# A change to a kernel

A Trainium2 kernel in Tile for eight cores. Each change is traced through the code before it is run; then its result is given, and at the end why.

## The inputs

From the reference program:

~~~python
kernel_name = 'mk_decoder_postln_d1_seqx_r4_ec7d72'
~~~

The reference program's inputs, by name, type and shape, before any split over the cores:

~~~text
x: bfloat16 [16, 256, 512]
ctx_2048: bfloat16 [16, 256, 512]
L0_attn_Wq: bfloat16 [512, 512]
L0_attn_bq: bfloat16 [512]
L0_attn_Bq: bfloat16 [16, 512]
L0_attn_Aq: bfloat16 [512, 16]
L0_attn_Wk: bfloat16 [512, 512]
L0_attn_bk: bfloat16 [512]
L0_attn_Bk: bfloat16 [16, 512]
L0_attn_Ak: bfloat16 [512, 16]
L0_attn_Wv: bfloat16 [512, 512]
L0_attn_bv: bfloat16 [512]
L0_attn_Bv: bfloat16 [16, 512]
L0_attn_Av: bfloat16 [512, 16]
L0_attn_Wo: bfloat16 [512, 512]
L0_attn_bo: bfloat16 [512]
L0_attn_Bo: bfloat16 [16, 512]
L0_attn_Ao: bfloat16 [512, 16]
L0_xattn_Wq: bfloat16 [256, 256]
L0_xattn_bq: bfloat16 [256]
L0_xattn_Wk: bfloat16 [256, 256]
L0_xattn_bk: bfloat16 [256]
L0_xattn_Wv: bfloat16 [256, 256]
L0_xattn_bv: bfloat16 [256]
L0_xattn_Wo: bfloat16 [256, 256]
L0_xattn_bo: bfloat16 [256]
L0_ffn_w_gating: bfloat16 [2, 512, 2048]
L0_ffn_w_linear: bfloat16 [2048, 512]
~~~

## The kernel

This version passes the check below.

~~~python
from collections import deque
import numpy as np
from concourse import mybir
AF = mybir.ActivationFunctionType
OP = mybir.AluOpType
AX = mybir.AxisListType
F32 = mybir.dt.float32
BF = mybir.dt.bfloat16
FH = mybir.dt.float16
I16 = mybir.dt.int16
CORES = ("core_a", "core_b", "hbm")
def input_shard_spec():
    return {
        "x": (CORES, None, None),
        "ctx_2048": (CORES, None, None),
        "L0_ffn_w_gating": (None, None, CORES),
        "L0_ffn_w_linear": (CORES, None),
    }
def _consts():
    c = np.zeros((128, 135), np.float32)
    c[:, 0:128] = np.eye(128)
    for p in range(128):
        if p % 32 == 0:
            c[p, 128] = 1.0
        c[p, 129 + (1 if p % 32 >= 16 else 0)] = 1.0
        if p < 64:
            c[p, 131 + p // 16] = 0.5
    return c
def kernel(tc, ins, outs):
    nc = tc.nc
    out = outs[0]
    P = 128
    SA_SCALE = 32.0 ** -0.5
    XA_SCALE = 0.25
    RNE_BF = 1.5 * 2.0 ** 27
    RNE_FH = 1.5 * 2.0 ** 30
    RNE_SUB = 1.5 * 2.0 ** 14
    SUB = 2.0 ** -6
    table = nc.inline_tensor(_consts(), name="ktable")
    with tc.sbuf_pool(name="per", bufs=1) as per, \
         tc.sbuf_pool(name="wk", bufs=2) as wk, \
         tc.psum_pool(name="pss", bufs=2) as pss, \
         tc.psum_pool(name="psm", bufs=4) as psm:
        wpool = tc.sbuf_pool(name="mid", bufs=1)
        wt = wpool.__enter__()
        def mtile(shape=(128, 512), dt=F32):
            return psm.tile(list(shape), dt, tag="m", name="m")
        xn = wk.tile([P, 4, 512], BF, tag="r2", name="xn")
        nc.sync.dma_start(out=xn[:], in_=ins["x"][:, :, :].flatten_outer_dims().rearrange("(c p) d -> p c d", p=P))
        tab = per.tile([P, 135], F32, name="tab")
        nc.scalar.dma_start(out=tab[:], in_=table[:])
        wn = {}
        an = wt.tile([P, 4, 64], BF, name="an")
        bmat = wt.tile([P, 512], BF, name="bmat")
        brow = wt.tile([8, P], BF, name="brow")
        brow2 = wt.tile([12, P], BF, name="brow2")
        amat = {n: wt.tile([P, 512], BF, name="am" + n) for n in "qkvo"}
        nc.vector.memset(bmat[64:128, :], 0.0)
        for n in "qkvo":
            nc.vector.memset(amat[n][64:128, :], 0.0)
        wqk = wk.tile([P, 2, 4, 512], BF, tag="big", name="wqk", bufs=4)
        wvo = wk.tile([P, 2, 4, 512], BF, tag="big", name="wvo", bufs=4)
        for i, n in enumerate("qkvo"):
            wn[n] = (wqk if i < 2 else wvo)[:, i % 2, :, :]
        def load_w(eng, n):
            eng.dma_start(out=wn[n], in_=ins["L0_attn_W" + n][:, :].rearrange("(c p) d -> p c d", p=P))
        def load_ab(eng, n):
            i = "qkvo".index(n)
            eng.dma_start(out=an[:, :, 16 * i:16 * i + 16], in_=ins["L0_attn_A" + n][:, :].rearrange("(p f) r -> p f r", p=P))
            eng.dma_start(out=bmat[16 * i:16 * i + 16, :], in_=ins["L0_attn_B" + n][:, :])
        def load_b(eng, tile, nm, r0, k):
            eng.dma_start(out=tile[r0:r0 + k, :], in_=ins[nm][:].rearrange("(c p) -> c p", p=P))
        load_w(nc.sync, "q")
        load_ab(nc.scalar, "q")
        load_w(nc.sync, "k")
        load_ab(nc.scalar, "k")
        load_ab(nc.gpsimd, "v")
        load_ab(nc.gpsimd, "o")
        load_b(nc.scalar, brow, "L0_attn_bq", 0, 4)
        load_b(nc.scalar, brow, "L0_attn_bk", 4, 4)
        load_w(nc.sync, "v")
        ctx = per.tile([P, 4, 512], BF, name="ctx")
        nc.sync.dma_start(out=ctx[:], in_=ins["ctx_2048"][:, :, :].flatten_outer_dims().rearrange("(c p) d -> p c d", p=P))
        xw = {}
        for i, n in enumerate("kvqo"):
            xw[n] = wt.tile([P, 2, 256], BF, name="xw" + n)
            nc.gpsimd.dma_start(out=xw[n][:], in_=ins["L0_xattn_W" + n][:, :].rearrange("(c p) d -> p c d", p=P))
        load_w(nc.sync, "o")
        for (nm, r0, k) in (("L0_xattn_bq", 0, 2), ("L0_xattn_bk", 2, 2), ("L0_xattn_bo", 4, 2), ("L0_xattn_bv", 6, 2), ("L0_attn_bv", 8, 4)):
            load_b(nc.sync, brow2, nm, r0, k)
        bob = per.tile([P, 512], BF, name="bob")
        nc.sync.dma_start(out=bob[:], in_=ins["L0_attn_bo"][:].partition_broadcast(P))
        fw = wk.tile([P, 3072], BF, tag="big", name="fw", bufs=4)
        for g in range(2):
            nc.sync.dma_start(
                out=fw[:, g * 1024:(g + 1) * 1024].rearrange("p (c h) -> p c h", c=4),
                in_=ins["L0_ffn_w_gating"][g, :, :].rearrange("(c p) h -> p c h", p=P))
        nc.sync.dma_start(out=fw[:, 2048:3072].rearrange("p (c f) -> p c f", c=2),
                          in_=ins["L0_ffn_w_linear"][:, :].rearrange("(c p) f -> p c f", p=P))
        idb = per.tile([P, P], BF, name="idb")
        nc.vector.tensor_copy(idb[:], tab[:, 0:128])
        idh = per.tile([P, P], FH, name="idh")
        nc.gpsimd.tensor_copy(idh[:], tab[:, 0:128])
        sel = per.tile([P, P], BF, name="sel")
        nc.gpsimd.tensor_copy(sel[:], tab[:, 128:129].to_broadcast([P, P]))
        mhalf = per.tile([P, 2], F32, name="mhalf")
        nc.gpsimd.memset(mhalf[:], -0.5)
        nmx = [per.tile([P, 2, 4, 32], BF, name=f"nmx{i}") for i in range(3)]
        for t in nmx:
            nc.gpsimd.memset(t[:], 0.0)
        xv = [per.tile([P, 4, 16, 17], FH, name=f"xv{b}") for b in range(2)]
        va = [wt.tile([P, 2, 16, 33], FH, name=f"sav{b}") for b in range(2)]
        for b in range(2):
            nc.gpsimd.memset(va[b][:, :, :, 32:33], 1.0)
            nc.gpsimd.memset(xv[b][:, :, :, 16:17], 1.0)
        wall = per.tile([P, 8, 3072], BF, name="wall")
        def quant_weights():
            for i in range(3):
                w = fw[:, i * 1024:(i + 1) * 1024]
                fa = wt.tile([P, 1024], BF, tag="sapT", name="fa", bufs=3)
                fb = wt.tile([P, 1024], BF, tag="sapT", name="fb", bufs=3)
                nc.vector.tensor_scalar(fa[:].bitcast(I16), w.bitcast(I16), RNE_BF, RNE_BF, OP.add, OP.subtract)
                nc.vector.tensor_scalar(w, w, -SUB, SUB, OP.max, OP.min)
                nc.vector.tensor_scalar(w, w, RNE_SUB, RNE_SUB, OP.add, OP.subtract)
                nc.vector.tensor_scalar(fb[:], fa[:], -SUB, SUB, OP.max, OP.min)
                nc.vector.tensor_tensor(fa[:], fa[:], fb[:], OP.subtract)
                nc.vector.tensor_tensor(w, w, fa[:], OP.add)
        xT = wt.tile([P, 4, 512], BF, name="xT")
        def x_transpose(b):
            for half in range(2):
                pt = mtile([P, 2, 2, P], BF)
                for d2 in range(2):
                    for c in range(2):
                        dc = half * 2 + d2
                        nc.tensor.transpose(pt[:, d2, c, :], xn[:, b * 2 + c, dc * P:(dc + 1) * P], idb[:])
                nc.vector.tensor_copy(xT[:, half * 2:half * 2 + 2, b * 256:(b + 1) * 256], pt[:].rearrange("p a c t -> p a (c t)"))
        weT = {}
        bcol = per.tile([P, 8], F32, name="bcol")
        bcol2 = per.tile([P, 12], F32, name="bcol2")
        def lora_prep():
            pa = mtile([64, 4, P], BF)
            for f in range(4):
                nc.tensor.transpose(pa[:, f, :], an[:, f, :], idb[:])
            for i, n in enumerate("qkvo"):
                nc.vector.tensor_scalar(amat[n][0:64, :].rearrange("r (p f) -> r f p", f=4), pa[:],
                                        tab[0:64, 131 + i:132 + i], None, OP.mult)
        def weff_dc(n, dc, eng):
            if n not in weT:
                weT[n] = wt.tile([P, 4, 512], FH, name="we" + n)
            pw = mtile()
            for oc in range(4):
                nc.tensor.matmul(pw[:, oc * P:(oc + 1) * P], lhsT=wn[n][:, oc, dc * P:(dc + 1) * P], rhs=idb[:],
                                 start=(oc == 0), stop=False, skip_group_check=True)
            nc.tensor.matmul(pw[:], lhsT=bmat[:, dc * P:(dc + 1) * P], rhs=amat[n][:], start=False, stop=True, skip_group_check=True)
            if eng == "v":
                nc.vector.tensor_copy(weT[n][:, dc, :], pw[:])
            else:
                nc.scalar.copy(weT[n][:, dc, :], pw[:])
        xwT = {}
        def xweff(n, eng):
            xwT[n] = per.tile([P, 2, 256], BF, name="xwT" + n)
            pt = mtile([P, 2, 2, P], BF)
            for cc in range(2):
                for oc in range(2):
                    nc.tensor.transpose(pt[:, cc, oc, :], xw[n][:, oc, cc * P:(cc + 1) * P], idb[:])
            src, dst = pt[:].rearrange("p a b c -> p a (b c)"), xwT[n][:]
            if eng == "v":
                nc.vector.tensor_copy(dst, src)
            else:
                nc.scalar.copy(dst, src)
        def ln_stats(r2):
            st = wk.tile([P, 2, 6], F32, tag="st", name="st")
            mv = wk.tile([P, 2, 2], F32, tag="mv", name="mv")
            for c in range(2):
                nc.vector.bn_stats(st[:, c, :], r2[:, c, :])
                nc.vector.bn_aggr(mv[:, c, :], st[:, c, :])
            rs = wk.tile([P, 2], F32, tag="rs", name="rs")
            ve = wk.tile([P, 2], F32, tag="ve", name="ve")
            nc.gpsimd.tensor_scalar(ve[:], mv[:, :, 1], 1e-5, 1.0, OP.add, OP.mult)
            nc.gpsimd.tensor_tensor(rs[:], ve[:], mhalf[:], OP.pow)
            return mv, rs
        x1h = [per.tile([P, 2, 512], FH, name=f"x1h_{b}") for b in range(2)]
        x2h = [per.tile([P, 2, 512], FH, name=f"x2h_{b}") for b in range(2)]
        xb = wt.tile([P, 4, 512], FH, name="xb")
        qT = [wt.tile([P, 4, 256], FH, name=f"saq{b}") for b in range(2)]
        kT = [wt.tile([P, 4, 256], FH, name=f"sak{b}") for b in range(2)]
        def sa_qk(b, i, mt2, eng):
            n, t = "qk"[i], (qT, kT)[i][b]
            tok = slice(b * 256, (b + 1) * 256)
            pq = mtile([P, 2, 256])
            for m in range(2):
                mt = mt2 * 2 + m
                for dc in range(4):
                    nc.tensor.matmul(pq[:, m, :], lhsT=weT[n][:, dc, mt * P:(mt + 1) * P], rhs=xT[:, dc, tok],
                                     start=(dc == 0), stop=(dc == 3), skip_group_check=True)
            if eng == "v":
                nc.vector.tensor_tensor(t[:, mt2 * 2:mt2 * 2 + 2, :], pq[:],
                                        bcol[:, i * 4 + mt2 * 2:i * 4 + mt2 * 2 + 2].unsqueeze(2).to_broadcast([P, 2, 256]), OP.add)
            else:
                for m in range(2):
                    mt = mt2 * 2 + m
                    nc.scalar.activation(t[:, mt, :], pq[:, m, :], AF.Identity, bias=bcol[:, i * 4 + mt:i * 4 + mt + 1])
        def sa_v(b, kc):
            pv = mtile()
            for dc in range(4):
                nc.tensor.matmul(pv[:], lhsT=xT[:, dc, b * 256 + kc * P:b * 256 + (kc + 1) * P], rhs=weT["v"][:, dc, :],
                                 start=(dc == 0), stop=(dc == 3))
            nc.scalar.copy(va[b][:, kc, :, 0:32], pv[:].rearrange("p (h e) -> p h e", e=32))
        def sa_max(i):
            k, j0 = i // 4, i % 4
            b, g = k // 4, k % 4
            ps = [mtile([P, 2, 256]) for _ in range(2)]
            for qc in range(2):
                for jj in range(2):
                    r = slice(32 * (j0 + jj), 32 * (j0 + jj) + 32)
                    nc.tensor.matmul(ps[jj][:, qc, :], lhsT=qT[b][r, g, qc * P:(qc + 1) * P], rhs=kT[b][r, g, :],
                                     start=True, stop=True, skip_group_check=True)
            for jj in range(2):
                nc.vector.tensor_reduce(nmx[k % 3][:, :, j0 + jj, 0], ps[jj][:], axis=AX.X, op=OP.max, negate=True)
        nmT = {}
        def sa_maxT(k):
            pn = mtile([P, 2, P], BF)
            for qc in range(2):
                nc.tensor.transpose(pn[:, qc, :], nmx[k % 3][:, qc, :, :].rearrange("p j g -> p (j g)"), idb[:])
            nmT[k] = wt.tile([P, 256], BF, tag="nmT", name="nmT", bufs=2)
            nc.vector.tensor_copy(nmT[k][:], pn[:].rearrange("p a b -> p (a b)"))
        pTs = {}
        def sa_exp(k, jp):
            b, g = k // 4, k % 4
            ps = pss.tile([P, 2, 2, 256], F32, tag="s", name="s2")
            for kc in range(2):
                for jj in range(2):
                    r = slice(32 * (jp * 2 + jj), 32 * (jp * 2 + jj) + 32)
                    nc.tensor.matmul(ps[:, jj, kc, :], lhsT=kT[b][r, g, kc * P:(kc + 1) * P], rhs=qT[b][r, g, :],
                                     start=True, stop=False, skip_group_check=True)
                for jj in range(2):
                    r = slice(32 * (jp * 2 + jj), 32 * (jp * 2 + jj) + 32)
                    nc.tensor.matmul(ps[:, jj, kc, :], lhsT=sel[r, :], rhs=nmT[k][r, :],
                                     start=False, stop=True, skip_group_check=True)
            pTs[k, jp] = wt.tile([P, 2, 2, 256], BF, tag="sapT", name="sapT", bufs=3)
            nc.scalar.activation(pTs[k, jp][:], ps[:], AF.Exp, scale=SA_SCALE)
        sapo = {}
        at = [wt.tile([P, 2, 512], FH, name=f"at{b}") for b in range(2)]
        def sa_pv(k, jp):
            b, g = k // 4, k % 4
            if jp == 0:
                sapo[k] = mtile([P, 2, 4, 33])
            po, pT = sapo[k], pTs.pop((k, jp))
            for jj in range(2):
                j = jp * 2 + jj
                for qc in range(2):
                    for kc in range(2):
                        nc.tensor.matmul(po[:, qc, j, :], lhsT=pT[:, jj, kc, qc * P:(qc + 1) * P], rhs=va[b][:, kc, g * 4 + j, :],
                                         start=(kc == 0), stop=(kc == 1), skip_group_check=True)
            if jp == 1:
                rec = wk.tile([P, 2, 4, 1], F32, tag="rec", name="rec")
                nc.vector.reciprocal(rec[:], po[:, :, :, 32:33])
                nc.vector.tensor_tensor(at[b][:, :, g * P:(g + 1) * P].rearrange("p q (j e) -> p q j e", e=32), po[:, :, :, 0:32],
                                        rec[:].to_broadcast([P, 2, 4, 32]), OP.mult)
        def sa_tail(b):
            aT = wt.tile([P, 4, 256], FH, tag="aT", name="aT", bufs=2)
            for half in range(2):
                pt = mtile([P, 2, 2, P], FH)
                for d2 in range(2):
                    for qc in range(2):
                        dc = half * 2 + d2
                        nc.tensor.transpose(pt[:, d2, qc, :], at[b][:, qc, dc * P:(dc + 1) * P], idh[:])
                nc.scalar.copy(aT[:, half * 2:half * 2 + 2, :], pt[:].rearrange("p a c t -> p a (c t)"))
                yield
            r2 = wk.tile([P, 2, 512], F32, tag="r2", name="r2")
            for qc in range(2):
                py = mtile()
                for dc in range(4):
                    nc.tensor.matmul(py[:], lhsT=aT[:, dc, qc * P:(qc + 1) * P], rhs=weT["o"][:, dc, :], start=(dc == 0), stop=(dc == 3))
                nc.vector.tensor_tensor(r2[:, qc, :], py[:], xb[:, b * 2 + qc, :], OP.add)
                yield
            mv, rs = ln_stats(r2)
            for qc in range(2):
                nc.vector.tensor_scalar(x1h[b][:, qc, :], r2[:, qc, :], mv[:, qc, 0:1], rs[:, qc:qc + 1], OP.subtract, OP.mult)
        xk = [per.tile([P, 2, 512], FH, name=f"xk{b}") for b in range(2)]
        def xattn_k(b, mt):
            pk = mtile()
            for cc_ in range(2):
                nc.tensor.matmul(pk[:], lhsT=xwT["k"][:, cc_, mt * P:(mt + 1) * P], rhs=ctx[:, b * 2 + cc_, :], start=(cc_ == 0), stop=(cc_ == 1))
            nc.scalar.activation(xk[b][:, mt, :], pk[:], AF.Identity, bias=bcol2[:, 2 + mt:3 + mt])
        def xattn_v(b, s2):
            pv = mtile([P, 2, 256])
            for s in range(2):
                sc = s2 * 2 + s
                for cc_ in range(2):
                    nc.tensor.matmul(pv[:, s, :], lhsT=ctx[:, b * 2 + cc_, sc * P:(sc + 1) * P], rhs=xwT["v"][:, cc_, :],
                                     start=(cc_ == 0), stop=(cc_ == 1), skip_group_check=True)
            nc.scalar.copy(xv[b][:, s2 * 2:s2 * 2 + 2, :, 0:16], pv[:].rearrange("p s (h e) -> p s h e", e=16))
        qmb = per.tile([P, 2, 2], F32, name="qmb")
        bo2 = per.tile([P, 2], F32, name="bo2")
        xq, oT, xpT, xpo = {}, {}, {}, {}
        def xattn_q(b):
            xq[b] = wk.tile([P, 2, 2, 512], FH, tag="xq", name="xq")
            oT[b] = wk.tile([P, 4, 256], FH, tag="oT", name="oT", bufs=2)
            for mt in range(2):
                pq = mtile()
                for cc_ in range(2):
                    nc.tensor.matmul(pq[:], lhsT=xwT["q"][:, cc_, mt * P:(mt + 1) * P], rhs=x1h[b][:, cc_, :], start=(cc_ == 0), stop=(cc_ == 1))
                for ab in range(2):
                    nc.vector.tensor_scalar(xq[b][:, mt, ab, :], pq[:], tab[:, 129 + ab:130 + ab], qmb[:, mt, ab:ab + 1], OP.mult, OP.add)
                yield
        def xa_scores(s):
            i, sc = s // 4, s % 4
            b, mt, ab, jp = i // 8, i // 4 % 2, i // 2 % 2, i % 2
            if sc == 0:
                xpT[i] = wk.tile([P, 4, 2, 512], BF, tag="big", name="xpT", bufs=4)
            ps = pss.tile([P, 2, 512], F32, tag="s", name="s3")
            for jj in range(2):
                j = jp * 2 + jj
                r = slice(32 * j, 32 * j + 32)
                nc.tensor.matmul(ps[:, jj, :], lhsT=xk[b][r, mt, sc * P:(sc + 1) * P], rhs=xq[b][r, mt, ab, :], start=True, stop=True)
            nc.scalar.activation(xpT[i][:, sc, :, :], ps[:], AF.Exp, scale=XA_SCALE)
        def xa_pv(s):
            i, t = s // 4, s % 4
            b, mt, ab, jp = i // 8, i // 4 % 2, i // 2 % 2, i % 2
            if jp == 0 and t == 0:
                xpo[i // 2] = mtile([P, 4, 4, 17])
            po = xpo[i // 2]
            for jj in range(2):
                j = jp * 2 + jj
                head = mt * 8 + j * 2 + ab
                for sc in range(4):
                    nc.tensor.matmul(po[:, t, j, :], lhsT=xpT[i][:, sc, jj, t * P:(t + 1) * P], rhs=xv[b][:, sc, head, :],
                                     start=(sc == 0), stop=(sc == 3), skip_group_check=True)
            if jp == 1 and t == 3:
                rec = wk.tile([P, 4, 4, 1], F32, tag="recx", name="recx")
                nc.vector.reciprocal(rec[:], po[:, :, :, 16:17])
                nc.vector.tensor_tensor(
                    oT[b][:, :, mt * P:(mt + 1) * P].rearrange("p t (j a e) -> p t j a e", a=2, e=16)[:, :, :, ab, :],
                    po[:, :, :, 0:16], rec[:].to_broadcast([P, 4, 4, 16]), OP.mult)
        x2qT = {}
        def xa_tail(b):
            oc_ = wk.tile([P, 2, 512], FH, tag="oc", name="oc", bufs=1)
            for cc_ in range(2):
                pt = mtile([P, 4, P], FH)
                for t in range(4):
                    nc.tensor.transpose(pt[:, t, :], oT[b][:, t, cc_ * P:(cc_ + 1) * P], idh[:])
                nc.vector.tensor_copy(oc_[:, cc_, :], pt[:].rearrange("p a b -> p (a b)"))
                yield
            r2 = wk.tile([P, 2, 512], F32, tag="r2", name="r2")
            for mt in range(2):
                py = mtile()
                for cc_ in range(2):
                    nc.tensor.matmul(py[:], lhsT=xwT["o"][:, cc_, mt * P:(mt + 1) * P], rhs=oc_[:, cc_, :], start=(cc_ == 0), stop=(cc_ == 1))
                nc.vector.scalar_tensor_tensor(r2[:, mt, :], py[:], bo2[:, mt:mt + 1], x1h[b][:, mt, :], OP.add, OP.add)
                yield
            mv, rs = ln_stats(r2)
            for c in range(2):
                nc.vector.tensor_scalar(x2h[b][:, c, :], r2[:, c, :], mv[:, c, 0:1], rs[:, c:c + 1], OP.subtract, OP.mult)
            x2q = wk.tile([P, 2, 512], FH, tag="x2q", name="x2q")
            nc.vector.tensor_scalar(x2q[:].bitcast(I16), x2h[b][:].bitcast(I16), RNE_FH, RNE_FH, OP.add, OP.subtract)
            x2qT[b] = x2q
        def x2_transpose(b, late):
            xT2 = late.tile([P, 4, 256], FH, tag="xT2", name="xT2", bufs=2)
            for half in range(2):
                pt = mtile([P, 2, 2, P], FH)
                for d2 in range(2):
                    for c in range(2):
                        dc = half * 2 + d2
                        nc.tensor.transpose(pt[:, d2, c, :], x2qT[b][:, c, dc * P:(dc + 1) * P], idh[:])
                nc.vector.tensor_copy(xT2[:, half * 2:half * 2 + 2, :], pt[:].rearrange("p a c t -> p a (c t)"))
                yield
            x2qT[b] = xT2
        res = per.tile([P, 2, 2, 512], BF, name="res")
        actq = {}
        def ffn_mm(b, r, g):
            pg = mtile([P, 2, 256])
            for c in range(2):
                for f in range(4):
                    off = g * 1024 + f * 256 + c * P
                    nc.tensor.matmul(pg[:, c, :], lhsT=wall[:, r, off:off + P], rhs=x2qT[b][:, f, :],
                                     start=(f == 0), stop=(f == 3), skip_group_check=True)
                    if f % 4 == 3:
                        yield None
            yield pg
        def ffn0_up(late):
            gr = late.tile([P, 16, 256], BF, name="gr")
            f1 = late.tile([P, 16, 256], BF, name="f1")
            for r in range(8):
                for g, dst in ((0, gr), (1, f1)):
                    for pg in ffn_mm(0, r, g):
                        if pg is None:
                            yield
                    nc.vector.tensor_copy(dst[:, r * 2:r * 2 + 2, :], pg[:])
            actq["gr"], actq["f1"] = gr, f1
        def ffn0_act(late):
            gr, f1 = actq["gr"], actq["f1"]
            act = late.tile([P, 16, 256], BF, tag="act", name="act", bufs=2)
            actq[0] = act
            for r in range(4):
                s = slice(r * 4, r * 4 + 4)
                nc.scalar.activation(gr[:, s, :], gr[:, s, :], AF.Gelu_apprx_tanh)
                nc.vector.tensor_tensor(f1[:, s, :], gr[:, s, :], f1[:, s, :], OP.mult)
                nc.vector.tensor_scalar(act[:, s, :].bitcast(I16), f1[:, s, :].bitcast(I16), RNE_BF, RNE_BF, OP.add, OP.subtract)
        def ffn_up(b, late):
            act = late.tile([P, 16, 256], BF, tag="act", name="act", bufs=2)
            actq[b] = act
            for r in range(8):
                for pg0 in ffn_mm(b, r, 0):
                    if pg0 is None:
                        yield
                ge = late.tile([P, 2, 256], BF, tag="ge", name="ge", bufs=2)
                nc.scalar.activation(ge[:], pg0[:], AF.Gelu_apprx_tanh)
                for pg1 in ffn_mm(b, r, 1):
                    if pg1 is None:
                        yield
                ar = late.tile([P, 2, 256], BF, tag="ar", name="ar", bufs=2)
                nc.vector.tensor_tensor(ar[:], pg1[:], ge[:], OP.mult)
                nc.vector.tensor_scalar(act[:, r * 2:r * 2 + 2, :].bitcast(I16), ar[:].bitcast(I16), RNE_BF, RNE_BF, OP.add, OP.subtract)
        def ffn_down(b, c):
            py = mtile()
            for hc in range(16):
                r, k = hc // 2, hc % 2
                nc.tensor.matmul(py[:], lhsT=actq[b][:, hc, c * P:(c + 1) * P], rhs=wall[:, r, 2048 + k * 512:2048 + (k + 1) * 512],
                                 start=(hc == 0), stop=(hc == 15))
                if hc % 2 == 1:
                    yield
            r2 = wk.tile([P, 512], F32, tag="r3", name="r3")
            nc.vector.tensor_tensor(r2[:], py[:], x2h[b][:, c, :], OP.add)
            st = wk.tile([P, 6], F32, tag="st3", name="st3")
            mv = wk.tile([P, 2], F32, tag="mv3", name="mv3")
            nc.vector.bn_stats(st[:], r2[:])
            nc.vector.bn_aggr(mv[:], st[:])
            rs = wk.tile([P, 1], F32, tag="rs3", name="rs3")
            nc.gpsimd.tensor_scalar(rs[:], mv[:, 1:2], 1e-5, 1.0, OP.add, OP.mult)
            nc.gpsimd.tensor_tensor(rs[:], rs[:], mhalf[:, 0:1], OP.pow)
            nc.vector.tensor_scalar(res[:, b, c, :], r2[:], mv[:, 0:1], rs[:], OP.subtract, OP.mult)
        def emit(b, c):
            every = wk.tile([P, 8, 512], BF, tag="big", name="every", bufs=4)
            with tc.collective(replica_groups=[list(range(8))], shared_outs=[every[:]], sems=1) as cc:
                (recv,) = cc.sems
                inc = cc.remote_dma_broadcast_einops(every[:], res[:, b, c, :], remote_sem=recv, repeat="R p f -> S p R f")
                cc.wait_inc(recv, inc, acquire=[every[:]])
            for h in range(2):
                eng = (nc.sync, nc.scalar)[h]
                eng.dma_start(out=out[:, c * P:(c + 1) * P, :].rearrange("(r b) p f -> b p r f", b=2)[b, :, h * 4:h * 4 + 4, :],
                              in_=every[:, h * 4:h * 4 + 4, :])
        fillers = deque()
        def fill(n=1):
            while n > 0 and fillers:
                try:
                    next(fillers[0])
                    n -= 1
                except StopIteration:
                    fillers.popleft()
        def each(*calls):
            for f, *a in calls:
                f(*a)
                yield
        def flush():
            while fillers:
                fill(1)
        x_transpose(0)
        lora_prep()
        for dc in range(4):
            weff_dc("q", dc, "va"[dc % 2])
        x_transpose(1)
        for dc in range(4):
            weff_dc("k", dc, "av"[dc % 2])
        pb = mtile([P, 8], BF)
        nc.tensor.transpose(pb[:], brow[:], idb[0:8, 0:8])
        nc.vector.tensor_copy(bcol[:], pb[:])
        for mt2 in range(2):
            sa_qk(0, 0, mt2, "av"[mt2])
            sa_qk(0, 1, mt2, "av"[mt2])
        def small_cols():
            pb2 = mtile([P, 12], BF)
            nc.tensor.transpose(pb2[:], brow2[:], idb[0:12, 0:12])
            nc.vector.tensor_copy(bcol2[:], pb2[:])
            for ab in range(2):
                nc.vector.tensor_scalar(qmb[:, :, ab], bcol2[:, 0:2], tab[:, 129 + ab:130 + ab], None, OP.mult)
            nc.gpsimd.tensor_copy(bvc[:], bcol2[:, 8:12].unsqueeze(2).to_broadcast([P, 4, P]))
            nc.gpsimd.tensor_copy(bvx[:], bcol2[:, 6:8])
        bvc = wt.tile([P, 4, P], FH, name="bvc")
        bvx = wt.tile([P, 2], BF, name="bvx")
        def fold_bv():
            pv = mtile()
            for dc in range(4):
                nc.tensor.matmul(pv[:], lhsT=bvc[:, dc, :], rhs=weT["o"][:, dc, :], start=(dc == 0), stop=(dc == 3))
            bos = wt.tile([P, 512], FH, name="bos")
            nc.vector.tensor_tensor(bos[:], pv[:], bob[:], OP.add)
            for c in range(4):
                nc.gpsimd.tensor_tensor(xb[:, c, :], xn[:, c, :], bos[:], OP.add)
        def fold_xbv():
            pv = mtile([P, 2])
            for mt in range(2):
                for cc_ in range(2):
                    nc.tensor.matmul(pv[:, mt:mt + 1], lhsT=xwT["o"][:, cc_, mt * P:(mt + 1) * P], rhs=bvx[:, cc_:cc_ + 1],
                                     start=(cc_ == 0), stop=(cc_ == 1), skip_group_check=True)
            nc.vector.tensor_tensor(bo2[:], pv[:], bcol2[:, 4:6], OP.add)
        with tc.manual_schedule(engines={mybir.EngineType.PE}):
            fillers.append(each(*[(weff_dc, "v", dc, "a") for dc in range(4)], (small_cols,), (sa_v, 0, 0), (sa_v, 0, 1)))
            fillers.append(each((sa_qk, 1, 0, 0, "a"), (sa_qk, 1, 1, 0, "a"), (xweff, "k", "a"), (xweff, "v", "a"), (sa_qk, 1, 0, 1, "a"), (sa_qk, 1, 1, 1, "a"),
                                (sa_v, 1, 0), (sa_v, 1, 1),
                                *[(weff_dc, "o", dc, "a") for dc in range(4)], (xweff, "q", "a"), (xweff, "o", "a"),
                                (fold_bv,), *[(xattn_k, 0, m) for m in range(2)], (fold_xbv,), *[(xattn_v, 0, m) for m in range(2)]))
            sa_max(0)
            fill(1)
            sa_max(2)
            fill(1)
            sa_max(4)
            fill(2)
            sa_maxT(0)
            fill(3)
            for k in range(8):
                sa_exp(k, 0)
                if k > 0:
                    sa_pv(k - 1, 1)
                if 4 * k + 6 < 32:
                    sa_max(4 * k + 6)
                fill(2)
                if k == 4:
                    fillers.append(sa_tail(0))
                    fillers.append(xattn_q(0))
                sa_exp(k, 1)
                sa_pv(k, 0)
                if 4 * k + 8 < 32:
                    sa_max(4 * k + 8)
                fill(2)
                if k < 7:
                    sa_maxT(k + 1)
            sa_pv(7, 1)
            flush()
            fillers.append(sa_tail(1))
            fillers.append(each(*[(xattn_k, 1, m) for m in range(2)], *[(xattn_v, 1, m) for m in range(2)]))
            fillers.append(xattn_q(1))
        with tc.manual_schedule(engines={mybir.EngineType.PE}):
            for s in range(32):
                xa_scores(s)
                if s >= 4:
                    xa_pv(s - 4)
                if s % 4 == 3:
                    fill(1)
            flush()
            quant_weights()
            with tc.collective(replica_groups=[list(range(8))], shared_outs=[wall[:]], sems=1) as cc:
                (recv,) = cc.sems
                inc = cc.remote_dma_broadcast_einops(wall[:], fw[:], remote_sem=recv, repeat="R p f -> S p R f")
                cc.wait_inc(recv, inc, acquire=[wall[:]])
            wpool.__exit__(None, None, None)
            with tc.sbuf_pool(name="late", bufs=1, reuse_waits="tile") as late:
                for s in range(32, 64):
                    xa_scores(s)
                    xa_pv(s - 4)
                    if s == 36:
                        fillers.append(xa_tail(0))
                        fillers.append(x2_transpose(0, late))
                        fillers.append(ffn0_up(late))
                    if s >= 38:
                        fill(1)
                for s in range(60, 64):
                    xa_pv(s)
                flush()
                ffn0_act(late)
                tail = xa_tail(1)
                fillers.append(ffn_down(0, 0))
                fillers.append(ffn_down(0, 1))
                for _ in tail:
                    fill(2)
                fill(6)
                for _ in x2_transpose(1, late):
                    fill(1)
                flush()
                emit(0, 0)
                emit(0, 1)
                fillers.append(ffn_up(1, late))
                flush()
                for c in range(2):
                    for _ in ffn_down(1, c):
                        pass
                    emit(1, c)
~~~

## The check

Each version is built for the chip and then run in the instruction-level simulator with its race detector on. The run must end, and the outputs must be finite and agree with the reference within bounds. A version can fail by a data race, a semaphore race, a deadlock, NaN or inf, wrong values, a read of memory that it has not written, or a refusal by the build. The simulator fills memory that was never written with NaN and refuses most reads of bytes that still belong to an earlier tile. Tile gives a tile its slot at its first write; tiles of one tag take their slots in the order in which the code first writes them, while other ready work may be reordered; a deadlock over slots is found when the kernel is built. The race detector takes semaphore waits and drains, with what follows from them, as order. Queue order serves between TensorE's matmuls and transposes, except in the row-tile case below; on another engine it does not order a compute instruction's write after an earlier compute instruction's read, whatever the distance. It also counts as data races, when nothing orders them, two engines on one PSUM bank and 32-partition quadrant, reads included; two matmuls from different row tiles of one tiling mode into one bank and quadrant; and two Pool instructions in which different Q7 cores both read or both write the same 16 partitions, the cores being counted from each operand's start partition. A wait on an engine's compute instruction covers its earlier compute instructions. Most reads of SBUF or PSUM bytes last written under another tensor's name are refused, padding included.

## Change 1, to the kernel above

~~~diff
--- before.py
+++ after.py
@@ -15,16 +15,17 @@
         "ctx_2048": (CORES, None, None),
         "L0_ffn_w_gating": (None, None, CORES),
         "L0_ffn_w_linear": (CORES, None),
+        **{f"L0_attn_W{n}": (("core_a", "core_b"), "hbm") for n in "qkvo"},
+        **{f"L0_attn_A{n}": (("core_a", "core_b"), None) for n in "qkvo"},
+        **{f"L0_attn_B{n}": (None, "hbm") for n in "qkvo"},
     }
 def _consts():
-    c = np.zeros((128, 135), np.float32)
+    c = np.zeros((128, 131), np.float32)
     c[:, 0:128] = np.eye(128)
     for p in range(128):
         if p % 32 == 0:
             c[p, 128] = 1.0
         c[p, 129 + (1 if p % 32 >= 16 else 0)] = 1.0
-        if p < 64:
-            c[p, 131 + p // 16] = 0.5
     return c
 def kernel(tc, ins, outs):
     nc = tc.nc
@@ -45,58 +46,58 @@
         wt = wpool.__enter__()
         def mtile(shape=(128, 512), dt=F32):
             return psm.tile(list(shape), dt, tag="m", name="m")
-        xn = wk.tile([P, 4, 512], BF, tag="r2", name="xn")
-        nc.sync.dma_start(out=xn[:], in_=ins["x"][:, :, :].flatten_outer_dims().rearrange("(c p) d -> p c d", p=P))
-        tab = per.tile([P, 135], F32, name="tab")
-        nc.scalar.dma_start(out=tab[:], in_=table[:])
-        wn = {}
-        an = wt.tile([P, 4, 64], BF, name="an")
-        bmat = wt.tile([P, 512], BF, name="bmat")
+        wnat = wt.tile([P, 4, 256], BF, name="wnat")
+        anat = wt.tile([P, P], BF, name="anat")
+        bnat = wt.tile([P, 256], BF, name="bnat")
+        nc.vector.memset(anat[:], 0.0)
+        nc.vector.memset(bnat[:], 0.0)
+        xw = wt.tile([P, 4, 2, 256], BF, name="xw")
         brow = wt.tile([8, P], BF, name="brow")
         brow2 = wt.tile([12, P], BF, name="brow2")
-        amat = {n: wt.tile([P, 512], BF, name="am" + n) for n in "qkvo"}
-        nc.vector.memset(bmat[64:128, :], 0.0)
-        for n in "qkvo":
-            nc.vector.memset(amat[n][64:128, :], 0.0)
-        wqk = wk.tile([P, 2, 4, 512], BF, tag="big", name="wqk", bufs=4)
-        wvo = wk.tile([P, 2, 4, 512], BF, tag="big", name="wvo", bufs=4)
-        for i, n in enumerate("qkvo"):
-            wn[n] = (wqk if i < 2 else wvo)[:, i % 2, :, :]
+        tab = per.tile([P, 131], F32, name="tab")
+        xn = wk.tile([P, 4, 512], BF, tag="r2", name="xn")
+        ctx = per.tile([P, 4, 512], BF, name="ctx")
+        bob = per.tile([P, 512], BF, name="bob")
+        fw = wk.tile([P, 3072], BF, tag="big", name="fw", bufs=4)
         def load_w(eng, n):
-            eng.dma_start(out=wn[n], in_=ins["L0_attn_W" + n][:, :].rearrange("(c p) d -> p c d", p=P))
-        def load_ab(eng, n):
-            i = "qkvo".index(n)
-            eng.dma_start(out=an[:, :, 16 * i:16 * i + 16], in_=ins["L0_attn_A" + n][:, :].rearrange("(p f) r -> p f r", p=P))
-            eng.dma_start(out=bmat[16 * i:16 * i + 16, :], in_=ins["L0_attn_B" + n][:, :])
+            eng.dma_start(out=wnat[:, "qkvo".index(n), :], in_=ins["L0_attn_W" + n][:, :])
+        def load_a(eng, n):
+            i = 32 * "qkvo".index(n)
+            eng.dma_start(out=anat[:, i:i + 16], in_=ins["L0_attn_A" + n][:, :])
+        def load_bm(eng, n):
+            i = 32 * "qkvo".index(n)
+            eng.dma_start(out=bnat[i:i + 16, :], in_=ins["L0_attn_B" + n][:, :])
+        def load_x(eng, b):
+            eng.dma_start(out=xn[:, 2 * b:2 * b + 2, :], in_=ins["x"][b, :, :].rearrange("(c p) d -> p c d", p=P))
         def load_b(eng, tile, nm, r0, k):
             eng.dma_start(out=tile[r0:r0 + k, :], in_=ins[nm][:].rearrange("(c p) -> c p", p=P))
+        nc.scalar.dma_start(out=tab[:], in_=table[:])
         load_w(nc.sync, "q")
-        load_ab(nc.scalar, "q")
-        load_w(nc.sync, "k")
-        load_ab(nc.scalar, "k")
-        load_ab(nc.gpsimd, "v")
-        load_ab(nc.gpsimd, "o")
-        load_b(nc.scalar, brow, "L0_attn_bq", 0, 4)
-        load_b(nc.scalar, brow, "L0_attn_bk", 4, 4)
-        load_w(nc.sync, "v")
-        ctx = per.tile([P, 4, 512], BF, name="ctx")
-        nc.sync.dma_start(out=ctx[:], in_=ins["ctx_2048"][:, :, :].flatten_outer_dims().rearrange("(c p) d -> p c d", p=P))
-        xw = {}
-        for i, n in enumerate("kvqo"):
-            xw[n] = wt.tile([P, 2, 256], BF, name="xw" + n)
-            nc.gpsimd.dma_start(out=xw[n][:], in_=ins["L0_xattn_W" + n][:, :].rearrange("(c p) d -> p c d", p=P))
-        load_w(nc.sync, "o")
-        for (nm, r0, k) in (("L0_xattn_bq", 0, 2), ("L0_xattn_bk", 2, 2), ("L0_xattn_bo", 4, 2), ("L0_xattn_bv", 6, 2), ("L0_attn_bv", 8, 4)):
-            load_b(nc.sync, brow2, nm, r0, k)
-        bob = per.tile([P, 512], BF, name="bob")
-        nc.sync.dma_start(out=bob[:], in_=ins["L0_attn_bo"][:].partition_broadcast(P))
-        fw = wk.tile([P, 3072], BF, tag="big", name="fw", bufs=4)
+        load_a(nc.scalar, "q")
+        load_a(nc.sync, "k")
+        load_w(nc.scalar, "k")
+        load_bm(nc.sync, "q")
+        load_bm(nc.scalar, "k")
+        for n in "vo":
+            load_w(nc.gpsimd, n)
+            load_a(nc.gpsimd, n)
+            load_bm(nc.gpsimd, n)
+        load_x(nc.sync, 0)
+        load_x(nc.scalar, 1)
+        for i, n in enumerate("qkvo"):
+            (nc.sync, nc.scalar)[i % 2].dma_start(out=xw[:, i, :, :], in_=ins["L0_xattn_W" + n][:, :].rearrange("(c p) d -> p c d", p=P))
         for g in range(2):
-            nc.sync.dma_start(
+            (nc.sync, nc.scalar)[g].dma_start(
                 out=fw[:, g * 1024:(g + 1) * 1024].rearrange("p (c h) -> p c h", c=4),
                 in_=ins["L0_ffn_w_gating"][g, :, :].rearrange("(c p) h -> p c h", p=P))
         nc.sync.dma_start(out=fw[:, 2048:3072].rearrange("p (c f) -> p c f", c=2),
                           in_=ins["L0_ffn_w_linear"][:, :].rearrange("(c p) f -> p c f", p=P))
+        load_b(nc.sync, brow, "L0_attn_bq", 0, 4)
+        load_b(nc.sync, brow, "L0_attn_bk", 4, 4)
+        for (nm, r0, k) in (("L0_xattn_bq", 0, 2), ("L0_xattn_bk", 2, 2), ("L0_xattn_bo", 4, 2), ("L0_xattn_bv", 6, 2), ("L0_attn_bv", 8, 4)):
+            load_b(nc.sync, brow2, nm, r0, k)
+        nc.sync.dma_start(out=bob[:], in_=ins["L0_attn_bo"][:].partition_broadcast(P))
+        nc.sync.dma_start(out=ctx[:], in_=ins["ctx_2048"][:, :, :].flatten_outer_dims().rearrange("(c p) d -> p c d", p=P))
         idb = per.tile([P, P], BF, name="idb")
         nc.vector.tensor_copy(idb[:], tab[:, 0:128])
         idh = per.tile([P, P], FH, name="idh")
@@ -134,40 +135,49 @@
                         dc = half * 2 + d2
                         nc.tensor.transpose(pt[:, d2, c, :], xn[:, b * 2 + c, dc * P:(dc + 1) * P], idb[:])
                 nc.vector.tensor_copy(xT[:, half * 2:half * 2 + 2, b * 256:(b + 1) * 256], pt[:].rearrange("p a c t -> p a (c t)"))
-        weT = {}
         bcol = per.tile([P, 8], F32, name="bcol")
         bcol2 = per.tile([P, 12], F32, name="bcol2")
+        mine = [wt.tile([P, 2, 2, P], FH, name=f"mine{i}") for i in range(2)]
+        allw = [wt.tile([P, 8, 2, 2, P], FH, name=f"allw{i}") for i in range(2)]
+        def weT(n, dc, mt=None):
+            i, m = divmod("qkvo".index(n), 2)
+            return allw[i][:, dc // 2::2, m, dc % 2, :] if mt is None else allw[i][:, 2 * mt + dc // 2, m, dc % 2, :]
+        am = wt.tile([P, P], BF, name="am")
         def lora_prep():
-            pa = mtile([64, 4, P], BF)
-            for f in range(4):
-                nc.tensor.transpose(pa[:, f, :], an[:, f, :], idb[:])
-            for i, n in enumerate("qkvo"):
-                nc.vector.tensor_scalar(amat[n][0:64, :].rearrange("r (p f) -> r f p", f=4), pa[:],
-                                        tab[0:64, 131 + i:132 + i], None, OP.mult)
-        def weff_dc(n, dc, eng):
-            if n not in weT:
-                weT[n] = wt.tile([P, 4, 512], FH, name="we" + n)
-            pw = mtile()
-            for oc in range(4):
-                nc.tensor.matmul(pw[:, oc * P:(oc + 1) * P], lhsT=wn[n][:, oc, dc * P:(dc + 1) * P], rhs=idb[:],
-                                 start=(oc == 0), stop=False, skip_group_check=True)
-            nc.tensor.matmul(pw[:], lhsT=bmat[:, dc * P:(dc + 1) * P], rhs=amat[n][:], start=False, stop=True, skip_group_check=True)
-            if eng == "v":
-                nc.vector.tensor_copy(weT[n][:, dc, :], pw[:])
-            else:
-                nc.scalar.copy(weT[n][:, dc, :], pw[:])
-        xwT = {}
+            pa = mtile([P, P], BF)
+            nc.tensor.transpose(pa[:], anat[:], idb[:])
+            nc.vector.tensor_scalar(am[:], pa[:], 0.5, None, OP.mult)
+        def weff(i):
+            pw = mtile([P, 2, 2, P])
+            for m in range(2):
+                for dl in range(2):
+                    nc.tensor.matmul(pw[:, m, dl, :], lhsT=wnat[:, 2 * i + m, dl * P:(dl + 1) * P], rhs=idb[:],
+                                     start=(m + dl == 0), stop=False, skip_group_check=True)
+            for m in range(2):
+                r = slice(32 * (2 * i + m), 32 * (2 * i + m) + 32)
+                for dl in range(2):
+                    nc.tensor.matmul(pw[:, m, dl, :], lhsT=bnat[r, dl * P:(dl + 1) * P], rhs=am[r, :],
+                                     start=False, stop=(m + dl == 2), skip_group_check=True)
+            nc.vector.tensor_copy(mine[i][:], pw[:])
+        xwt = {}
+        def xwT(n, cc, mt=None):
+            return xwt[n][:, cc, :] if mt is None else xwt[n][:, cc, mt * P:(mt + 1) * P]
         def xweff(n, eng):
-            xwT[n] = per.tile([P, 2, 256], BF, name="xwT" + n)
+            xwt[n] = per.tile([P, 2, 256], BF, name="xwT" + n)
             pt = mtile([P, 2, 2, P], BF)
             for cc in range(2):
                 for oc in range(2):
-                    nc.tensor.transpose(pt[:, cc, oc, :], xw[n][:, oc, cc * P:(cc + 1) * P], idb[:])
-            src, dst = pt[:].rearrange("p a b c -> p a (b c)"), xwT[n][:]
+                    nc.tensor.transpose(pt[:, cc, oc, :], xw[:, "qkvo".index(n), oc, cc * P:(cc + 1) * P], idb[:])
+            src, dst = pt[:].rearrange("p a b c -> p a (b c)"), xwt[n][:]
             if eng == "v":
                 nc.vector.tensor_copy(dst, src)
             else:
                 nc.scalar.copy(dst, src)
+        def gather(dst, src):
+            with tc.collective(replica_groups=[list(range(8))], shared_outs=[dst], sems=1) as cc:
+                (recv,) = cc.sems
+                inc = cc.remote_dma_broadcast_einops(dst, src, remote_sem=recv, repeat="R p f -> S p R f")
+                cc.wait_inc(recv, inc, acquire=[dst])
         def ln_stats(r2):
             st = wk.tile([P, 2, 6], F32, tag="st", name="st")
             mv = wk.tile([P, 2, 2], F32, tag="mv", name="mv")
@@ -191,7 +201,7 @@
             for m in range(2):
                 mt = mt2 * 2 + m
                 for dc in range(4):
-                    nc.tensor.matmul(pq[:, m, :], lhsT=weT[n][:, dc, mt * P:(mt + 1) * P], rhs=xT[:, dc, tok],
+                    nc.tensor.matmul(pq[:, m, :], lhsT=weT(n, dc, mt), rhs=xT[:, dc, tok],
                                      start=(dc == 0), stop=(dc == 3), skip_group_check=True)
             if eng == "v":
                 nc.vector.tensor_tensor(t[:, mt2 * 2:mt2 * 2 + 2, :], pq[:],
@@ -203,7 +213,7 @@
         def sa_v(b, kc):
             pv = mtile()
             for dc in range(4):
-                nc.tensor.matmul(pv[:], lhsT=xT[:, dc, b * 256 + kc * P:b * 256 + (kc + 1) * P], rhs=weT["v"][:, dc, :],
+                nc.tensor.matmul(pv[:].rearrange("p (r o) -> p r o", r=4), lhsT=xT[:, dc, b * 256 + kc * P:b * 256 + (kc + 1) * P], rhs=weT("v", dc),
                                  start=(dc == 0), stop=(dc == 3))
             nc.scalar.copy(va[b][:, kc, :, 0:32], pv[:].rearrange("p (h e) -> p h e", e=32))
         def sa_max(i):
@@ -271,7 +281,7 @@
             for qc in range(2):
                 py = mtile()
                 for dc in range(4):
-                    nc.tensor.matmul(py[:], lhsT=aT[:, dc, qc * P:(qc + 1) * P], rhs=weT["o"][:, dc, :], start=(dc == 0), stop=(dc == 3))
+                    nc.tensor.matmul(py[:].rearrange("p (r o) -> p r o", r=4), lhsT=aT[:, dc, qc * P:(qc + 1) * P], rhs=weT("o", dc), start=(dc == 0), stop=(dc == 3))
                 nc.vector.tensor_tensor(r2[:, qc, :], py[:], xb[:, b * 2 + qc, :], OP.add)
                 yield
             mv, rs = ln_stats(r2)
@@ -281,14 +291,14 @@
         def xattn_k(b, mt):
             pk = mtile()
             for cc_ in range(2):
-                nc.tensor.matmul(pk[:], lhsT=xwT["k"][:, cc_, mt * P:(mt + 1) * P], rhs=ctx[:, b * 2 + cc_, :], start=(cc_ == 0), stop=(cc_ == 1))
+                nc.tensor.matmul(pk[:], lhsT=xwT("k", cc_, mt), rhs=ctx[:, b * 2 + cc_, :], start=(cc_ == 0), stop=(cc_ == 1))
             nc.scalar.activation(xk[b][:, mt, :], pk[:], AF.Identity, bias=bcol2[:, 2 + mt:3 + mt])
         def xattn_v(b, s2):
             pv = mtile([P, 2, 256])
             for s in range(2):
                 sc = s2 * 2 + s
                 for cc_ in range(2):
-                    nc.tensor.matmul(pv[:, s, :], lhsT=ctx[:, b * 2 + cc_, sc * P:(sc + 1) * P], rhs=xwT["v"][:, cc_, :],
+                    nc.tensor.matmul(pv[:, s, :], lhsT=ctx[:, b * 2 + cc_, sc * P:(sc + 1) * P], rhs=xwT("v", cc_),
                                      start=(cc_ == 0), stop=(cc_ == 1), skip_group_check=True)
             nc.scalar.copy(xv[b][:, s2 * 2:s2 * 2 + 2, :, 0:16], pv[:].rearrange("p s (h e) -> p s h e", e=16))
         qmb = per.tile([P, 2, 2], F32, name="qmb")
@@ -300,7 +310,7 @@
             for mt in range(2):
                 pq = mtile()
                 for cc_ in range(2):
-                    nc.tensor.matmul(pq[:], lhsT=xwT["q"][:, cc_, mt * P:(mt + 1) * P], rhs=x1h[b][:, cc_, :], start=(cc_ == 0), stop=(cc_ == 1))
+                    nc.tensor.matmul(pq[:], lhsT=xwT("q", cc_, mt), rhs=x1h[b][:, cc_, :], start=(cc_ == 0), stop=(cc_ == 1))
                 for ab in range(2):
                     nc.vector.tensor_scalar(xq[b][:, mt, ab, :], pq[:], tab[:, 129 + ab:130 + ab], qmb[:, mt, ab:ab + 1], OP.mult, OP.add)
                 yield
@@ -346,7 +356,7 @@
             for mt in range(2):
                 py = mtile()
                 for cc_ in range(2):
-                    nc.tensor.matmul(py[:], lhsT=xwT["o"][:, cc_, mt * P:(mt + 1) * P], rhs=oc_[:, cc_, :], start=(cc_ == 0), stop=(cc_ == 1))
+                    nc.tensor.matmul(py[:], lhsT=xwT("o", cc_, mt), rhs=oc_[:, cc_, :], start=(cc_ == 0), stop=(cc_ == 1))
                 nc.vector.scalar_tensor_tensor(r2[:, mt, :], py[:], bo2[:, mt:mt + 1], x1h[b][:, mt, :], OP.add, OP.add)
                 yield
             mv, rs = ln_stats(r2)
@@ -455,16 +465,20 @@
         def flush():
             while fillers:
                 fill(1)
+        lora_prep()
+        weff(0)
+        gather(allw[0][:].rearrange("p r n d o -> p r (n d o)"), mine[0][:].rearrange("p n d o -> p (n d o)"))
+        weff(1)
+        gather(allw[1][:].rearrange("p r n d o -> p r (n d o)"), mine[1][:].rearrange("p n d o -> p (n d o)"))
         x_transpose(0)
-        lora_prep()
-        for dc in range(4):
-            weff_dc("q", dc, "va"[dc % 2])
         x_transpose(1)
-        for dc in range(4):
-            weff_dc("k", dc, "av"[dc % 2])
+        for n in "kvqo":
+            xweff(n, "v")
         pb = mtile([P, 8], BF)
         nc.tensor.transpose(pb[:], brow[:], idb[0:8, 0:8])
         nc.vector.tensor_copy(bcol[:], pb[:])
+        quant_weights()
+        gather(wall[:], fw[:])
         for mt2 in range(2):
             sa_qk(0, 0, mt2, "av"[mt2])
             sa_qk(0, 1, mt2, "av"[mt2])
@@ -481,7 +495,7 @@
         def fold_bv():
             pv = mtile()
             for dc in range(4):
-                nc.tensor.matmul(pv[:], lhsT=bvc[:, dc, :], rhs=weT["o"][:, dc, :], start=(dc == 0), stop=(dc == 3))
+                nc.tensor.matmul(pv[:].rearrange("p (r o) -> p r o", r=4), lhsT=bvc[:, dc, :], rhs=weT("o", dc), start=(dc == 0), stop=(dc == 3))
             bos = wt.tile([P, 512], FH, name="bos")
             nc.vector.tensor_tensor(bos[:], pv[:], bob[:], OP.add)
             for c in range(4):
@@ -490,15 +504,13 @@
             pv = mtile([P, 2])
             for mt in range(2):
                 for cc_ in range(2):
-                    nc.tensor.matmul(pv[:, mt:mt + 1], lhsT=xwT["o"][:, cc_, mt * P:(mt + 1) * P], rhs=bvx[:, cc_:cc_ + 1],
+                    nc.tensor.matmul(pv[:, mt:mt + 1], lhsT=xwT("o", cc_, mt), rhs=bvx[:, cc_:cc_ + 1],
                                      start=(cc_ == 0), stop=(cc_ == 1), skip_group_check=True)
             nc.vector.tensor_tensor(bo2[:], pv[:], bcol2[:, 4:6], OP.add)
         with tc.manual_schedule(engines={mybir.EngineType.PE}):
-            fillers.append(each(*[(weff_dc, "v", dc, "a") for dc in range(4)], (small_cols,), (sa_v, 0, 0), (sa_v, 0, 1)))
-            fillers.append(each((sa_qk, 1, 0, 0, "a"), (sa_qk, 1, 1, 0, "a"), (xweff, "k", "a"), (xweff, "v", "a"), (sa_qk, 1, 0, 1, "a"), (sa_qk, 1, 1, 1, "a"),
-                                (sa_v, 1, 0), (sa_v, 1, 1),
-                                *[(weff_dc, "o", dc, "a") for dc in range(4)], (xweff, "q", "a"), (xweff, "o", "a"),
-                                (fold_bv,), *[(xattn_k, 0, m) for m in range(2)], (fold_xbv,), *[(xattn_v, 0, m) for m in range(2)]))
+            fillers.append(each((small_cols,), (sa_v, 0, 0), (sa_v, 0, 1)))
+            fillers.append(each((sa_qk, 1, 0, 0, "a"), (sa_qk, 1, 1, 0, "a"), (sa_qk, 1, 0, 1, "a"), (sa_qk, 1, 1, 1, "a"),
+                                (sa_v, 1, 0), (sa_v, 1, 1), (fold_bv,), *[(xattn_k, 0, m) for m in range(2)], (fold_xbv,), *[(xattn_v, 0, m) for m in range(2)]))
             sa_max(0)
             fill(1)
             sa_max(2)
@@ -506,14 +518,14 @@
             sa_max(4)
             fill(2)
             sa_maxT(0)
-            fill(3)
+            fill(1)
             for k in range(8):
                 sa_exp(k, 0)
                 if k > 0:
                     sa_pv(k - 1, 1)
                 if 4 * k + 6 < 32:
                     sa_max(4 * k + 6)
-                fill(2)
+                fill(1)
                 if k == 4:
                     fillers.append(sa_tail(0))
                     fillers.append(xattn_q(0))
@@ -521,7 +533,7 @@
                 sa_pv(k, 0)
                 if 4 * k + 8 < 32:
                     sa_max(4 * k + 8)
-                fill(2)
+                fill(1)
                 if k < 7:
                     sa_maxT(k + 1)
             sa_pv(7, 1)
@@ -537,11 +549,6 @@
                 if s % 4 == 3:
                     fill(1)
             flush()
-            quant_weights()
-            with tc.collective(replica_groups=[list(range(8))], shared_outs=[wall[:]], sems=1) as cc:
-                (recv,) = cc.sems
-                inc = cc.remote_dma_broadcast_einops(wall[:], fw[:], remote_sem=recv, repeat="R p f -> S p R f")
-                cc.wait_inc(recv, inc, acquire=[wall[:]])
             wpool.__exit__(None, None, None)
             with tc.sbuf_pool(name="late", bufs=1, reuse_waits="tile") as late:
                 for s in range(32, 64):
~~~

### Trace

1. The diff, hunk by hunk.
 - `input_shard_spec`: the attn W is split into 4 row shards and 2 column shards, A into 4 row shards, B into 2 column shards.
 - `_consts`/`tab`: 135 columns become 131.
 - Loads: new `wnat` [128,4,256], `anat` [128,128], `bnat` [128,256], one `xw` [128,4,2,256]; `wqk`/`wvo` leave tag "big"; queues are reshuffled.
 - `mine`, `allw`, `weT(n, dc, mt)`, `am`, new `lora_prep`, new `weff(i)` with one PSUM tile `pw` of tag "m"; `xwT` becomes a function; `gather` is added.
 - Matmul operands in `sa_qk`, `sa_v`, `sa_tail`, `xattn_*`, `xa_tail`, `fold_bv`, `fold_xbv` use the functions.
 - Prologue: two weight gathers, `xweff` on VectorE, early `quant_weights` and `gather(wall[:], fw[:])`.
 - The fillers lose their `weff_dc`/`xweff` entries, some fill counts shrink, and the late quantisation and collective go.

2. Shapes of the shards. W 512x512 becomes 128x256, which is `wnat[:, i, :]`. A 512x16 becomes 128x16, at `anat[:, 32i:32i+16]`. B 16x512 becomes 16x256, at `bnat[32i:32i+16, :]`. Are the padding columns and rows 16 to 31 of each group written? `nc.vector.memset(anat[:], 0.0)` and the same for `bnat` cover the whole tiles, and the DMAs overwrite parts under the same tile names, so Tile tracks that write-after-write. No unwritten byte is read.

3. Index of the gathered weights. Rank order is core_a, core_b, hbm, so rank = 2*mt + h, with mt the 128-row output block and h the 256-column half. `allw[i][:, 2 * mt + dc // 2, m, dc % 2, :]` at dc=0, mt=0 is rank 0, dl 0; at dc=2, mt=1 it is rank 3, dl 0; at dc=3, mt=3 it is rank 7, dl 1. The moving form `dc // 2::2` gives ranks 0,2,4,6 for dc=1 and 1,3,5,7 for dc=3: shape [128,4,128], matching the `pv` view with r=4. `divmod` sends q,k to i=0 and v,o to i=1, as `weff` stores them. Values agree.

4. LoRA term. `pa` is the transpose of `anat`, so `am[32i + r, p]` is 0.5*A[p, r]. `bnat[r, dl*P:...]` as stationary has K=32 rows, and the product is out[d, p] = sum over r of B[r, d]*0.5*A[p, r], with rows 16 to 31 zero on both sides. The old code had the same 0.5 factor. The arithmetic is right.

5. Flags in `weff`. `pw = mtile([P, 2, 2, P])` is 2*2*128 fp32 = 512 fp32 = 2048 bytes: exactly one bank, all four quadrants. The first matmul (m=0, dl=0) alone has start; it clears the bank's bits. The other three K=128 matmuls find clear bits and overwrite; the four K=32 matmuls then find set bits and add. `stop` holds at m=1, dl=1 only. Is a partial sum lost? No second start occurs, so no.

6. Row tiles in `weff`. The second loop runs, for i=0:
 - m=0: `r` = 0:32, dl 0 and 1, writing pw columns 0 to 255;
 - m=1: `r` = 32:64, dl 0 and 1, writing pw columns 256 to 511.
 For i=1 the rows are 64:96 and 96:128. Both operands start at the same partition in each case, so the row tile is (0), (32), (64), (96). The output is `pw` in every case: one bank, partitions 0 to 127. Does something separate the m=0, dl=1 matmul from the m=1, dl=0 matmul? They are neighbours on TensorE, of the same mode (32 rows, 128 columns), and no other engine touches `pw` until the final `tensor_copy`. Only queue order stands between them. The Trainium skill's page "PSUM — Partial Sum Buffer" states that two TensorE writes from different row tiles of one tiling mode into one bank and quadrant raise a collision, and that software must synchronise them. Disjoint columns of the bank do not help. Tile gives two TensorE instructions queue order only, which the check accepts except across row tiles. This is an unordered pair.

7. Does the passing code have the same shape? In `sa_exp`, `ps` is [P,2,2,256] F32, 4096 bytes, so jj=0 and jj=1 lie in different banks, and each bank sees one row tile. In `sa_max` each jj has its own `ps[jj]`. In `xa_scores`, `ps[:, jj, :]` is one bank per jj. There each concurrent row tile has its own bank; `weff` alone puts two into one bank. The old `weff_dc` used a K=128 `bmat`, with zero rows, hence one row tile.

8. The K=128 matmuls before the K=32 ones use the full array and are a different mode, so they add no further pair. The earlier `lora_prep` transposes write another tile.

9. Slots and space. Tag "big" loses two tiles of 8 KiB demand but keeps 4 slots; `fw` is the first user, then `xpT`. In `wt`, `an`, `bmat`, `amat` (about 5.5 KiB) and the four `weT` tiles (16 KiB) go; `wnat`, `anat`, `bnat`, `am`, `mine` (5 KiB) and `allw` (16 KiB) come. Growth is nil. Tag "sapT" now serves `fa`/`fb` before the attention tiles, three passes over 3 slots, all 2048 bytes, each read before the next needs it; no cycle appears.

10. Gathers. `mine[i]` flattened is 512 FP16 per partition and `allw[i]` is [P, 8, 512]; `repeat` matches. Each has its own `recv` with its own `wait_inc` and acquire. `wall` is written whole before `ffn_mm` reads it. `fw` is quantised before its gather by tile tracking.

11. Filler counts. Before `sa_exp(0, 0)` the fills total 1+1+2+1 = 5: `small_cols`, `sa_v` twice, `sa_qk(1,0,0)`, `sa_qk(1,1,0)`. Two per k follow. `sa_max(16)` at k=2 needs block 0 of b=1: fills 4 and 5. `sa_max(24)` at k=4 needs block 1: fills 6 and 7 in k=0. `sa_v(1, ·)` are fills 8 and 9 in k=1, before `sa_pv(4, 0)`. `fold_bv` is fill 10, ahead of `sa_tail(0)` in the deque. Every producer precedes its reader.

12. Weighing. Shapes, indices, space, slots and fillers hold. One fault stands, in step 6: `weff(0)` and again `weff(1)` issue neighbouring matmuls from row tiles 0 and 32 (64 and 96) into the single bank of `pw`, ordered by the queue alone, on every schedule and near the start of the run. The forecast is that the race detector reports a data race in PSUM there.

Verdict before the run: it fails with a data race (chance of passing: 5 in 100).

### Result

The version failed with a data race.

~~~text
concourse.bass_interp.WorkerRaceCondition: Worker process crashed during simulation: 1 (exit code 1), 2 (exit code 1), 3 (exit code 1), 4 (exit code 1), 5 (exit code 1), 6 (exit code 1), 7 (exit code 1), 8 (exit code 1)
Worker 1 raised bass_rust.PsumBankConflict: PSUM bank conflict (core 0): PE WRITE(m_203) and the earlier PE WRITE(m_203) both use PSUM bank 7, partitions 0-31, and nothing orders them: the earlier instruction is PE instruction #14 and engine PE is only synchronized with PE instructions through #2. PSUM collision: two Tensor Engine matmuls from different row tiles (stationary operands at SBUF partitions 0 and 32, tiling mode 32x128) write the same PSUM bank quadrant (partitions 0-127 and 0-127) without ordering. The PE array runs different row tiles of one tiling mode concurrently; on trn2 this [cut]
Prior Instruction I-209 :  PE Matmult out=[dt.float32@m_203_set+128:[[512, 128], [1, 128]]] in=[dt.bfloat16@am_183_set:[[128, 32], [1, 128]], dt.bfloat16@bnat_111_set+128:[[256, 32], [1, 128]]] start_tensor_calc=False stop_tensor_calc=False tile_size=(32, 128) tile_position=(0, 0) ldweights=False  layer=timed_kernel
Current Instruction I-210 :  PE Matmult out=[dt.float32@m_203_set+256:[[512, 128], [1, 128]]] in=[dt.bfloat16@am_183_set+4096:[[128, 32], [1, 128]], dt.bfloat16@bnat_111_set+8192:[[256, 32], [1, 128]]] start_tensor_calc=False stop_tensor_calc=False tile_size=(32, 128) tile_position=(32, 0) ldweights=False  layer=timed_kernel
Prior Instruction Traceback:
File "kernel.py", line 469, in kernel
weff(0)
File "kernel.py", line 159, in weff
nc.tensor.matmul(pw[:, m, dl, :], lhsT=bnat[r, dl * P:(dl + 1) * P], rhs=am[r, :],
~~~

## Trying a fix

Step 6 of the trace found it: I-209 is the m=0, dl=1 product of `weff(0)` at tile_position (0, 0), I-210 the m=1, dl=0 product at (32, 0). Both write `m_203` in bank 7 with queue order alone. Each m needs its own bank, for `weff(1)` too.

~~~diff
--- before.py
+++ after.py
@@ -149,15 +149,16 @@
             nc.vector.tensor_scalar(am[:], pa[:], 0.5, None, OP.mult)
         def weff(i):
-            pw = mtile([P, 2, 2, P])
+            pw = [mtile([P, 2, P]) for _ in range(2)]
             for m in range(2):
                 for dl in range(2):
-                    nc.tensor.matmul(pw[:, m, dl, :], lhsT=wnat[:, 2 * i + m, dl * P:(dl + 1) * P], rhs=idb[:],
-                                     start=(m + dl == 0), stop=False, skip_group_check=True)
+                    nc.tensor.matmul(pw[m][:, dl, :], lhsT=wnat[:, 2 * i + m, dl * P:(dl + 1) * P], rhs=idb[:],
+                                     start=(dl == 0), stop=False, skip_group_check=True)
             for m in range(2):
                 r = slice(32 * (2 * i + m), 32 * (2 * i + m) + 32)
                 for dl in range(2):
-                    nc.tensor.matmul(pw[:, m, dl, :], lhsT=bnat[r, dl * P:(dl + 1) * P], rhs=am[r, :],
-                                     start=False, stop=(m + dl == 2), skip_group_check=True)
-            nc.vector.tensor_copy(mine[i][:], pw[:])
+                    nc.tensor.matmul(pw[m][:, dl, :], lhsT=bnat[r, dl * P:(dl + 1) * P], rhs=am[r, :],
+                                     start=False, stop=(dl == 1), skip_group_check=True)
+            for m in range(2):
+                nc.vector.tensor_copy(mine[i][:, m, :, :], pw[m][:])
         xwt = {}
         def xwT(n, cc, mt=None):
~~~

Each bank now sees one 32-row tile, after full-array matmuls of another mode. One start per bank clears its bits, and both halves of `mine[i]` are copied before the gather. Two tiles per call fit the four slots of tag "m", and a reused slot waits for its copy. SBUF totals stay. The main risk is a fault in the early gathers or the regrouped fillers that the first stop hid; none shows in the code. Chance of passing: 77 in 100.

The patched version passed the check.

The run confirms that one bank per `m` closes the race, in `weff(0)` and `weff(1)`; the patched version was not run on a chip. The patch cures the fault and keeps all of the change. It takes a second slot of tag "m" and one more VectorE copy per call. "Each m needs its own bank" is too strong: a 128-row contraction with the other groups' rows zero could share one bank.

## Why change 1 failed

The deciding rule is on the Trainium skill's PSUM page and in the message: different row tiles of one tiling mode run concurrently and may not write one bank and quadrant unordered. Before the change, `weff_dc` contracted over the whole of `bmat`, with the other rows of `amat[n]` zero, so only one row tile wrote.

A chip would be expected to raise the collision too: the page measured error 1004 at four or more fp32 columns per matmul, and 128 are written here.

The trace in hindsight. Step 6 decided it, naming the exact pair that the message reports, and step 7 rightly contrasted `sa_exp`, `sa_max` and `xa_scores`, where each row tile has its own bank. One small slip: step 8 says "The earlier `lora_prep` transposes", but the changed `lora_prep` issues one `nc.tensor.transpose`. The other counts recompute: 5.5 KiB removed, 5 KiB plus 16 KiB added, five fills before `sa_exp(0, 0)`.

Step 3's rank order was assumed. The patched version keeps `weT` and the gathers and passes, so that doubt is settled, as are those on space and fillers. The failing run stopped before it reported the like pair in `weff(1)`, rows 64 and 96; the patch separates that one too.

To carry over. When a full-height contraction is cut into operand slices on different row tiles, check which PSUM bank each slice's matmul writes: two different row tiles of one tiling mode writing one bank and quadrant need an order that the TensorE queue does not give.
